# A change to a kernel

A Trainium2 kernel in raw Bass. Each change is traced through the code before it is run; then its result is given, and at the end why.

## The inputs

From the reference program:

~~~python
kernel_name = 'mk_adaln_ffn_d1_seqx_r4_d19bf0'
~~~

The reference program's inputs, by name, type and shape:

~~~text
x: float32 [128, 64, 1024]
itok_B_8_3872: int32 [128]
L0_cond_log_dt: float32 [64]
L0_cond_C: float32 [64, 64, 2]
L0_cond_log_A_real: float32 [64, 64]
L0_cond_A_imag: float32 [64, 64]
L0_cond_D: float32 [64]
L0_ffn_W_base: float32 [1024, 1024]
L0_ffn_b_base: float32 [1024]
L0_ffn_W_router: float32 [8, 1024]
L0_ffn_A: float32 [8, 16, 1024]
L0_ffn_B: float32 [8, 1024, 16]
~~~

## The kernel

This version passes the check below. Parts that the changes do not touch are left out, as marked.

~~~python
from contextlib import ExitStack
import math
import numpy as np
import concourse.bass as bass
from concourse import mybir
F32 = mybir.dt.float32
F32R = mybir.dt.float32r
I32 = mybir.dt.int32
AX_X = mybir.AxisListType.X
ALU = mybir.AluOpType
ACT = mybir.ActivationFunctionType
P = 128
BANK = 512
MAGIC = 1.5 * 2.0 ** 23
LOG2E = 1.0 / math.log(2.0)
LN2_HI = 0.693359375
LN2_LO = math.log(2.0) - LN2_HI
TWO_PI_1 = 6.28125
TWO_PI_2 = math.floor((2 * math.pi - TWO_PI_1) * 2.0 ** 20) / 2.0 ** 20
TWO_PI_3 = 2 * math.pi - TWO_PI_1 - TWO_PI_2
PI_BELOW = 3.1415925
def s4d_lora_ffn(nc, x, lengths, log_dt, C, log_A_real, A_imag, D, W_base, b_base, W_router, A_lora, B_lora, out):
    B, H, L = x.shape
    N = A_imag.shape[1]
    E, R, _ = A_lora.shape
    O = W_base.shape[0]
    ER = E * R
    NC = L // P
    HALF = NC // 2
    HC = HALF * P
    assert B == P and ER == P and 2 * N == P and HC == BANK and O == L and H % 4 == 0
    SCALING = 32.0 / R
    COLS = O + ER + E
    SEG = [0, 388, 776, COLS]
    LSEG = [0, 388, 776, O]
    A0, R0 = O - SEG[2], O + ER - SEG[2]
    HP = H // 2
    NV = NC - 1
    UNROLL = 4
    GP = UNROLL // 2
    NPOS = P + 1
    LAM_RE, FCOL, LAM_IM = P, NPOS, 2 * NPOS
    TROW = 2 * NPOS + 2
    KROW = 2 * P
    ROUTE_STEPS, GEN_STEPS, TAB_STEPS, KSUM_STEPS = 10, 6, 6, 2
    STATE_STEPS = 2 * (NV - 1)
    tab_dram = nc.dram_tensor("tab_dram", [H, P, TROW], F32, kind="Internal")
    k_dram = nc.dram_tensor("k_dram", [H, 2, KROW], F32, kind="Internal")
    with ExitStack() as ctx:
        def sb(name, shape, dt=F32):
            return ctx.enter_context(nc.sbuf_tensor(name, shape, dt))
        def sem(name):
            return ctx.enter_context(nc.semaphore(name))
# ... lines 54 to 64 left out
        pos = sb("pos", [P, NPOS])
        parity = sb("parity", [P, 2])
        signs = sb("signs", [P, 2, GP])
        coef = sb("coef", [P, 5, HP])
        d_rows = sb("d_rows", [2, HP])
        x_slot = sb("x_slot", [P, UNROLL, L])
        xm = sb("xm", [P, L])
        u_hi = sb("u_hi", [P, 2, NC, P], F32R)
        u_lo = sb("u_lo", [P, 2, NC, P], F32R)
# ... lines 74 to 77 left out
        toep = sb("toep", [P, UNROLL, 2, P], F32R)
        g_hi = sb("g_hi", [P, P], F32R)
        g_lo = sb("g_lo", [P, P], F32R)
        f_hi = sb("f_hi", [P, 2, P], F32R)
        f_lo = sb("f_lo", [P, 2, P], F32R)
        state = sb("state", [P, NV, P])
        cross = sb("cross", [P, P])
        s_hi = sb("s_hi", [P, NV, P], F32R)
        s_lo = sb("s_lo", [P, NV, P], F32R)
# ... lines 87 to 90 left out
        before = sb("before", [P, E, E])
# ... lines 92 to 98 left out
        cur = sb("cur", [P, 5, GP])
        theta = sb("theta", [P, GP, NPOS])
        turns = sb("turns", [P, GP, NPOS])
        decay = sb("decay", [P, GP, NPOS])
# ... lines 103 to 106 left out
        comb = sb("comb", [P, 2, GP, TROW])
        k_full = sb("k_full", [2, GP, P])
        k_split = sb("k_split", [2, 2, GP, P], F32R)
# ... lines 110 to 123 left out
        def bank(name):
            return ctx.enter_context(nc.psum_tensor(name, [P, BANK], F32))
        ps_base = [bank(f"ps_base{s}") for s in range(3)]
        ps_y = [bank(f"ps_y{s}") for s in range(2)]
        ps_u = [bank(f"ps_u{s}") for s in range(2)]
        ps_h = bank("ps_h")
        params_in = sem("params_in")
        lens_in = sem("lens_in")
        bias_in = sem("bias_in")
        d_in = sem("d_in")
# ... lines 134 to 150 left out
        cur_ready = sem("cur_ready")
        gen_chain = sem("gen_chain")
        angle_ready = sem("angle_ready")
        decay_arg = sem("decay_arg")
        sincos_ready = sem("sincos_ready")
        tab_chain = sem("tab_chain")
        comb_ready = sem("comb_ready")
        tab_stored = sem("tab_stored")
        k_summed = sem("k_summed")
        ksum_chain = sem("ksum_chain")
        k_ready = sem("k_ready")
        k_stored = sem("k_stored")
        x_loaded = [sem(f"x_loaded{i}") for i in range(UNROLL)]
        tab_loaded = [sem(f"tab_loaded{i}") for i in range(UNROLL)]
        toep_loaded = [sem(f"toep_loaded{i}") for i in range(UNROLL)]
# ... lines 166 to 173 left out
        gf_lo_ready = sem("gf_lo_ready")
        v_done = sem("v_done")
        v_copied = sem("v_copied")
# ... lines 177 to 179 left out
        s_lo_ready = sem("s_lo_ready")
        conv_done = sem("conv_done")
# ... lines 182 to 194 left out
        NB = O // P
# ... lines 196 to 198 left out
        B_UNIT = len(units)
        NUNITS = B_UNIT + 3
# ... lines 201 to 203 left out
        def weight_unit(pe, u):
            if u >= 4:
                pe.wait_ge(wt_lo_ready, u - 3)
            dst = unit_bank[u % 4]
            if u < B_UNIT:
                blk, _, c0 = units[u]
                pe.wait_ge(stage_in[blk % 4], 16 * (blk // 4 + 1))
                for k in range(HALF):
                    mm = pe.transpose(dst[:, k * P:(k + 1) * P], stage[:, blk % 4, (c0 + k) * P:(c0 + k + 1) * P],
                                      ident[:])
            elif u < B_UNIT + 2:
                pe.wait_ge(stage_in[b_slot], 16 * (len(blocks) // 4) + 16 * E)
                for k in range(HALF):
                    c = (u - B_UNIT) * HALF + k
                    mm = pe.transpose(dst[:, k * P:(k + 1) * P], stage[:, b_slot, c * P:(c + 1) * P], ident[:])
            else:
                pe.wait_ge(router_in, 16)
                for c in range(NC):
                    mm = pe.transpose(dst[:, c * E:(c + 1) * E], router_stage[:, c * P:(c + 1) * P], ident[0:E, 0:E])
            mm.then_inc(wt_turned, 1)
        def unit_views(u):
            src = unit_bank[u % 4]
            if u < B_UNIT:
                _, col, c0 = units[u]
                return (src[:].rearrange("p (c n) -> p c n", c=HALF), w_hi[:, c0:c0 + HALF, col:col + P],
                        w_lo[:, c0:c0 + HALF, col:col + P], 1.0)
            if u < B_UNIT + 2:
                at = (u - B_UNIT) * HC
                return src[:], b2_hi[:, at:at + HC], b2_lo[:, at:at + HC], SCALING
            return (src[:, 0:NC * E].rearrange("p (c n) -> p c n", c=NC), w_hi[:, :, O + ER:COLS],
                    w_lo[:, :, O + ER:COLS], 1.0)
        def tab_source(h):
            return tab_dram[h, :, 0:TROW - 1]
        def toeplitz_source(h):
            return bass.AP(k_dram, h * (2 * KROW) + 1, [[1, P], [KROW, 2], [1, P]])
        xm_reversed = bass.AP(xm, P - 1, [[L, P], [P, NC], [-1, P]])
        chunked = "p (c n) -> p c n"
        block = ctx.enter_context(nc.Block())
        @block.sync
        def _(sp):
            def load_tab(h, j):
                sp.dma_start(tab[:, j, 0:TROW - 1], tab_source(h)).then_inc(tab_loaded[j], 16)
            def load_toep(h, j):
                sp.dma_start(toep[:, j, :, :].bitcast(F32), toeplitz_source(h)).then_inc(toep_loaded[j], 16)
# ... lines 248 to 300 left out
            def head(i, j, g=None, last=False):
                if j == 1 and not last:
                    store_tables(g)
                if not last or j + 3 < UNROLL:
                    load_tab(i + 3, (j + 3) % UNROLL)
                if j == 2 and not last:
                    store_k(g)
                if not last or j + 2 < UNROLL:
                    load_toep(i + 2, (j + 2) % UNROLL)
                for s in range(3):
                    sp.wait_ge(out_ready[s], i + 1)
                sp.dma_start(out[:, i, :], x_slot[:, j, :]).then_inc(stored[j], 16)
# ... lines 313 to 323 left out
        def _(pool):
            count = [0]
            def link(ins):
                count[0] += 1
                ins.then_inc(pool_chain, 1)
                pool.wait_ge(pool_chain, count[0])
            def iota(dst, pattern, base=0, channel=0):
                return pool.iota(dst, pattern, base=base, channel_multiplier=channel,
                                 allow_small_or_imprecise_dtypes=True)
# ... lines 333 to 356 left out
            def mask_x(i, j, loads):
                pool.wait_ge(x_loaded[j], loads)
                pool.tensor_tensor(xm_reversed, x_slot[:, j, :].rearrange(chunked, c=NC),
                                   mask_rows[:].rearrange(chunked, c=NC), ALU.mult).then_inc(x_masked, 1)
                pool.wait_ge(x_masked, i + 1)
                pool.tensor_tensor(x_slot[:, j, :], x_slot[:, j, :], bias_rows[:], ALU.add).then_inc(x_biased, 1)
            def over_pairs(q):
                return cur[:, q, :].unsqueeze(2).broadcast_to([P, GP, NPOS])
            def decay_argument(g):
                pool.wait_ge(cur_ready, g + 1)
                pool.tensor_tensor(decay[:], over_pairs(0), pos[:].unsqueeze(1).broadcast_to([P, GP, NPOS]),
                                   ALU.mult).then_inc(decay_arg, 1)
            def tables(g, first=False):
                done = [0]
                def then(ins):
                    done[0] += 1
                    ins.then_inc(tab_chain, 1)
                    pool.wait_ge(tab_chain, TAB_STEPS * g + done[0])
                if not first:
                    pool.wait_ge(tab_stored, 64 * g)
                    pool.wait_ge(k_summed, g)
                pool.wait_ge(sincos_ready, 3 * g + 3)
                e_re, e_im = comb[:, 0, :, 0:NPOS], comb[:, 1, :, 0:NPOS]
                f_re, f_im = comb[:, 0, :, FCOL:FCOL + NPOS], comb[:, 1, :, FCOL:FCOL + NPOS]
                pool.tensor_tensor(e_im, decay[:], sines[:], ALU.mult)
                then(pool.tensor_tensor(e_re, decay[:], cosines[:], ALU.mult))
                pool.tensor_tensor(term_a[:], e_re, over_pairs(2), ALU.mult)
                then(pool.tensor_tensor(term_b[:], e_im, over_pairs(3), ALU.mult))
                then(pool.tensor_tensor(f_re, term_a[:], term_b[:], ALU.subtract))
                pool.tensor_tensor(term_a[:], e_im, over_pairs(4), ALU.mult)
                then(pool.tensor_tensor(term_b[:], e_re, over_pairs(3), ALU.mult))
                then(pool.tensor_tensor(f_im, term_a[:], term_b[:], ALU.subtract))
                then(pool.tensor_tensor(comb[:, :, :, LAM_IM], comb[:, 1, :, P].unsqueeze(1).broadcast_to([P, 2, GP]),
                                        signs[:], ALU.mult))
                assert done[0] == TAB_STEPS
                pool.tensor_tensor(comb[:, 1, :, LAM_RE], comb[:, 0, :, LAM_RE], signs[:, 0, :],
                                   ALU.mult).then_inc(comb_ready, 1)
# ... lines 394 to 401 left out
            with pool.Fori(0, H // UNROLL - 1) as t:
                for j in range(UNROLL):
                    i = UNROLL * t + j
                    if j == 0:
                        decay_argument(t + 1)
                    if j == 1:
                        tables(t + 1)
                    pool.wait_ge(u_turned, 2 * i + 6)
                    mask_x(i + 3, (j + 3) % UNROLL, 16 * t + 16 + 16 * ((j + 3) // UNROLL))
            i = H - UNROLL
            pool.wait_ge(u_turned, 2 * i + 6)
            mask_x(i + 3, UNROLL - 1, 16 * (H // UNROLL))
        @block.scalar
        def _(act):
            def weight_high(u):
                act.wait_ge(wt_turned, u + 1)
                src, hi, _, factor = unit_views(u)
                act.activation(hi, src, ACT.Copy, scale=factor).then_inc(wt_hi_ready, 1)
            def group_functions(g):
                act.wait_ge(angle_ready, 2 * g + 1)
                act.activation(sines[:], theta[:], ACT.Sin).then_inc(sincos_ready, 1)
                act.wait_ge(angle_ready, 2 * g + 2)
                act.activation(cosines[:], turns[:], ACT.Sin, scale=-1.0, bias=half_pi[:]).then_inc(sincos_ready, 1)
                act.wait_ge(decay_arg, g + 1)
                act.activation(decay[:], decay[:], ACT.Exp).then_inc(sincos_ready, 1)
            def split_u(i, j):
                for half in range(2):
                    act.wait_ge(u_turned, 2 * i + half + 1)
                    c = slice(half * HALF, (half + 1) * HALF)
                    act.activation(u_hi[:, j % 2, c, :], ps_u[half][:].rearrange(chunked, c=HALF),
                                   ACT.Copy).then_inc(u_hi_ready, 1)
            def split_gf(i, j):
                act.wait_ge(g_turned, i + 1)
                act.activation(g_hi[:], ps_h[:, 0:P], ACT.Copy).then_inc(gf_hi_ready, 1)
                act.activation(f_hi[:, j % 2, :], tab[:, j % UNROLL, FCOL + 1:FCOL + NPOS],
                               ACT.Copy).then_inc(gf_hi_ready, 1)
            def copy_v(i):
                act.wait_ge(v_done, i + 1)
                act.activation(state[:, 0:HALF, :], ps_u[0][:].rearrange(chunked, c=HALF), ACT.Copy)
                act.activation(state[:, HALF:NV, :], ps_u[1][:, 0:(NV - HALF) * P].rearrange(chunked, c=NV - HALF),
                               ACT.Copy).then_inc(v_copied, 1)
# ... lines 443 to 450 left out
            def split_state(i, half):
                a, b = (0, HALF - 1) if half == 0 else (HALF - 1, NV)
                act.wait_ge(state_chain, STATE_STEPS * i + 2 * (b - 1))
                act.activation(s_hi[:, a:b, :], state[:, a:b, :], ACT.Copy).then_inc(s_hi_ready, 1)
            def states(i, j, half):
                for c in ((1, 2) if half == 0 else range(3, NV)):
                    cross_terms(i, j, c)
                split_state(i, half)
            def split_y(i, half):
                act.wait_ge(y_masked, 2 * i + half + 1)
                c = slice(half * HALF, (half + 1) * HALF)
                act.activation(y_hi[:, c, :], ym[:, c, :], ACT.Copy).then_inc(y_hi_ready, 1)
# ... lines 463 to 466 left out
            act.activation(small[4][:, 0:N], small[2][:, 0:N], ACT.Sin, scale=0.5).then_inc(half_sin, 1)
            act.activation(small[5][:, 0:N], small[3][:, 0:N], ACT.Sin, scale=-0.5,
                           bias=half_pi[0:H, :]).then_inc(half_sin, 1)
            group_functions(0)
            for u in range(UNITS_1, UNITS_2):
                weight_high(u)
            split_u(0, 0)
            act.wait_ge(tab_loaded[0], 16)
            split_gf(0, 0)
            act.wait_ge(pad_stored, 16)
# ... lines 477 to 481 left out
            split_u(1, 1)
            act.wait_ge(tab_loaded[1], 16)
            split_gf(1, 1)
            split_y(0, 0)
            split_y(0, 1)
            copy_v(1)
            def head(i, j, t=None, ahead1=True, ahead2=True):
                if ahead1:
                    states(i + 1, j + 1, 0)
                if ahead2:
                    split_u(i + 2, j + 2)
                    k = (j + 2) % UNROLL
                    loads = 16 * (H // UNROLL) if t is None else 16 * t + 16 + 16 * ((j + 2) // UNROLL)
                    act.wait_ge(tab_loaded[k], loads)
                    act.wait_ge(conv_done, 2 * i + 2)
                    split_gf(i + 2, j + 2)
                if ahead1:
                    states(i + 1, j + 1, 1)
                act.wait_ge(below_ready, i + 1)
                act.activation(weight[:], below[:], ACT.Exp).then_inc(weight_ready, 1)
                if ahead2:
                    act.wait_ge(s_lo_ready, 2 * i + 4)
                    copy_v(i + 2)
                act.wait_ge(hw_turned, i + 1)
                act.activation(hwt_hi[:], ps_h[:, 0:P], ACT.Copy).then_inc(hwt_hi_ready, 1)
                if ahead1:
                    split_y(i + 1, 0)
                    split_y(i + 1, 1)
                if j == 0 and t is not None:
                    group_functions(t + 1)
            with act.Fori(0, H // UNROLL - 1) as t:
                for j in range(UNROLL):
                    head(UNROLL * t + j, j, t)
            for i in range(H - UNROLL, H):
                head(i, i % UNROLL, None, i + 1 < H, i + 2 < H)
        @block.vector
        def _(dve):
            count = [0]
            def link(ins):
                count[0] += 1
                ins.then_inc(dve_chain, 1)
                dve.wait_ge(dve_chain, count[0])
            def ts(o, i, s1, s2, op0, op1):
                link(dve.tensor_scalar(o, i, s1, s2, op0, op1))
            def tt(o, a, b, op):
                link(dve.tensor_tensor(o, a, b, op))
            def stt(o, a, s, b, op0, op1):
                link(dve.scalar_tensor_tensor(out=o, in0=a, scalar=s, in1=b, op0=op0, op1=op1))
# ... lines 530 to 545 left out
            def reduce_angle(then, r, q):
                then(dve.tensor_scalar(q, r, 1 / (2 * math.pi), MAGIC, ALU.mult, ALU.add))
                then(dve.tensor_scalar(q, q, -MAGIC, None, ALU.add, ALU.bypass))
                for part in (TWO_PI_1, TWO_PI_2, TWO_PI_3):
                    then(dve.scalar_tensor_tensor(out=r, in0=q, scalar=-part, in1=r, op0=ALU.mult, op1=ALU.add))
            def magnitude(dst, src):
                return dve.scalar_tensor_tensor(out=dst, in0=src, scalar=-1.0, in1=src, op0=ALU.mult, op1=ALU.max)
            def group_angles(g, first=False):
                done = [0]
                def then(ins):
                    done[0] += 1
                    ins.then_inc(gen_chain, 1)
                    dve.wait_ge(gen_chain, GEN_STEPS * g + done[0])
                if not first:
                    dve.wait_ge(comb_ready, g)
                dve.tensor_copy(cur[:], coef[:, :, bass.ds(GP * g, GP)]).then_inc(cur_ready, 1)
                dve.wait_ge(cur_ready, g + 1)
                then(dve.tensor_tensor(theta[:], cur[:, 1, :].unsqueeze(2).broadcast_to([P, GP, NPOS]),
                                       pos[:].unsqueeze(1).broadcast_to([P, GP, NPOS]), ALU.mult))
                reduce_angle(then, theta[:], turns[:])
                dve.tensor_scalar(theta[:], theta[:], -PI_BELOW, PI_BELOW, ALU.max,
                                  ALU.min).then_inc(angle_ready, 1)
                dve.wait_ge(angle_ready, 2 * g + 1)
                magnitude(turns[:], theta[:]).then_inc(angle_ready, 1)
                assert done[0] == GEN_STEPS
            def split_k(g):
                dve.wait_ge(k_summed, g + 1)
                dve.tensor_copy(k_full[:], ps_u[0][0:2, 0:GP * P].rearrange(chunked, c=GP)).then_inc(ksum_chain, 1)
                dve.wait_ge(ksum_chain, KSUM_STEPS * g + 1)
                dve.tensor_tensor(k_full[:, :, 0], k_full[:, :, 0], d_rows[:, bass.ds(GP * g, GP)],
                                  ALU.add).then_inc(ksum_chain, 1)
                dve.wait_ge(ksum_chain, KSUM_STEPS * g + 2)
                dve.tensor_copy(k_split[:, 0, :, :], k_full[:]).then_inc(k_ready, 1)
                dve.wait_ge(k_ready, 2 * g + 1)
                dve.tensor_tensor(k_split[:, 1, :, :], k_full[:], k_split[:, 0, :, :].bitcast(F32),
                                  ALU.subtract).then_inc(k_ready, 1)
            def weight_low(u):
                dve.wait_ge(wt_hi_ready, u + 1)
                src, hi, lo, factor = unit_views(u)
                dve.scalar_tensor_tensor(out=lo, in0=src, scalar=factor, in1=hi.bitcast(F32),
                                         op0=ALU.mult, op1=ALU.subtract).then_inc(wt_lo_ready, 1)
            def split_u(i, j):
                for half in range(2):
                    dve.wait_ge(u_hi_ready, 2 * i + half + 1)
                    c = slice(half * HALF, (half + 1) * HALF)
                    dve.tensor_tensor(u_lo[:, j % 2, c, :], ps_u[half][:].rearrange(chunked, c=HALF),
                                      u_hi[:, j % 2, c, :].bitcast(F32), ALU.subtract).then_inc(u_lo_ready, 1)
            def split_gf(i, j):
                dve.wait_ge(gf_hi_ready, 2 * i + 2)
                dve.tensor_tensor(g_lo[:], ps_h[:, 0:P], g_hi[:].bitcast(F32), ALU.subtract).then_inc(gf_lo_ready, 1)
                dve.tensor_tensor(f_lo[:, j % 2, :], tab[:, j % UNROLL, FCOL + 1:FCOL + NPOS],
                                  f_hi[:, j % 2, :].bitcast(F32), ALU.subtract).then_inc(gf_lo_ready, 1)
            def states(i, j, half):
                for c in ((1, 2) if half == 0 else range(3, NV)):
                    at = STATE_STEPS * i + 2 * (c - 1)
                    if c == 1:
                        dve.wait_ge(v_copied, i + 1)
                    else:
                        dve.wait_ge(state_chain, at)
                    dve.scalar_tensor_tensor(out=state[:, c, :], in0=state[:, c - 1, :],
                                             scalar=tab[:, j % UNROLL, LAM_RE:LAM_RE + 1], in1=state[:, c, :],
                                             op0=ALU.mult, op1=ALU.add).then_inc(state_chain, 1)
                    dve.wait_ge(state_chain, at + 1)
                    dve.wait_ge(cross_ready, (NV - 1) * i + c)
                    dve.tensor_tensor(state[:, c, :], state[:, c, :], cross[:], ALU.add).then_inc(state_chain, 1)
                a, b = (0, HALF - 1) if half == 0 else (HALF - 1, NV)
                dve.wait_ge(s_hi_ready, 2 * i + half + 1)
                dve.tensor_tensor(s_lo[:, a:b, :], state[:, a:b, :], s_hi[:, a:b, :].bitcast(F32),
                                  ALU.subtract).then_inc(s_lo_ready, 1)
            def mask_y(i, half):
                dve.wait_ge(conv_done, 2 * i + half + 1)
                c = slice(half * HALF, (half + 1) * HALF)
                dve.tensor_tensor(ym[:, c, :], ps_y[half][:].rearrange(chunked, c=HALF),
                                  mask_cols[:, c, :], ALU.mult).then_inc(y_masked, 1)
            def split_y(i, half):
                dve.wait_ge(y_hi_ready, 2 * i + half + 1)
                c = slice(half * HALF, (half + 1) * HALF)
                dve.tensor_tensor(y_lo[:, c, :], ym[:, c, :], y_hi[:, c, :].bitcast(F32),
                                  ALU.subtract).then_inc(y_lo_ready, 1)
            def route(i):
                done = [0]
                def then(ins):
                    done[0] += 1
                    ins.then_inc(route_chain, 1)
                    dve.wait_ge(route_chain, ROUTE_STEPS * i + done[0])
# ... lines 631 to 648 left out
            def split_hw(i):
                dve.wait_ge(hwt_hi_ready, i + 1)
                dve.tensor_tensor(hwt_lo[:], ps_h[:, 0:P], hwt_hi[:].bitcast(F32),
                                  ALU.subtract).then_inc(hwt_lo_ready, 1)
            def sum_out(i, j):
                dve.wait_ge(x_biased, i + 1)
                for s_ in range(3):
                    dve.wait_ge(lora_done, 3 * i + s_ + 1)
                    a, b = LSEG[s_], LSEG[s_ + 1]
                    dve.tensor_tensor(x_slot[:, j, a:b], ps_base[s_][:, 0:b - a], x_slot[:, j, a:b],
                                      ALU.add).then_inc(out_ready[s_], 1)
# ... lines 660 to 708 left out
            turned = ps_h[:, 0:5 * H].rearrange("p (k h two) -> p k h two", k=5, two=2)
            dve.tensor_copy(coef[0:N, :, :], turned[0:N, :, :, 0]).then_inc(coef_ready, 1)
            dve.tensor_copy(coef[N:P, :, :], turned[N:P, :, :, 1]).then_inc(coef_ready, 1)
            dve.wait_ge(coef_ready, 2)
            dve.wait_ge(const_ready, 6)
            group_angles(0, first=True)
            for u in range(UNITS_1, UNITS_2):
                weight_low(u)
            dve.wait_ge(d_in, 16)
            split_k(0)
            split_u(0, 0)
            split_gf(0, 0)
            states(0, 0, 0)
# ... lines 722 to 728 left out
            split_y(0, 0)
            mask_y(0, 1)
            split_y(0, 1)
            def head(i, j, t=None, ahead1=True, ahead2=True):
                if j == 2 and t is not None:
                    split_k(t + 1)
                if ahead1:
                    states(i + 1, j + 1, 0)
                if ahead2:
                    split_u(i + 2, j + 2)
                    split_gf(i + 2, j + 2)
                if ahead1:
                    states(i + 1, j + 1, 1)
                route(i)
                if j == 0 and t is not None:
                    group_angles(t + 1)
                split_hw(i)
                if ahead1:
                    mask_y(i + 1, 0)
                    split_y(i + 1, 0)
                    mask_y(i + 1, 1)
                sum_out(i, j)
                if ahead1:
                    split_y(i + 1, 1)
            with dve.Fori(0, H // UNROLL - 1) as t:
                for j in range(UNROLL):
                    head(UNROLL * t + j, j, t)
            for i in range(H - UNROLL, H):
                head(i, i % UNROLL, None, i + 1 < H, i + 2 < H)
        @block.tensor
        def _(pe):
            def turn_x(i):
                pe.wait_ge(x_masked, i + 1)
                for half in range(2):
                    for k in range(HALF):
                        c = half * HALF + k
                        mm = pe.transpose(ps_u[half][:, k * P:(k + 1) * P], xm[:, c * P:(c + 1) * P], ident[:])
                    mm.then_inc(u_turned, 1)
            def turn_g(i, j, loads):
                pe.wait_ge(tab_loaded[j % UNROLL], loads)
                pe.transpose(ps_h[:, 0:P], tab[:, j % UNROLL, 0:P], ident[:]).then_inc(g_turned, 1)
            def input_product(i, j):
                pe.wait_ge(u_lo_ready, 2 * i + 2)
                pe.wait_ge(gf_lo_ready, 2 * i + 2)
                for half in range(2):
                    a, b = half * HALF, min((half + 1) * HALF, NV)
                    for n, (g, u) in enumerate(((g_hi, u_hi), (g_hi, u_lo), (g_lo, u_hi))):
                        mm = pe.matmul(ps_u[half][:, 0:(b - a) * P], g[:], u[:, j % 2, a:b, :],
                                       start=(n == 0), stop=(n == 2))
                mm.then_inc(v_done, 1)
            def conv(i, j, loads):
                pe.wait_ge(toep_loaded[j % UNROLL], loads)
                for half in range(2):
                    c = slice(half * HALF, (half + 1) * HALF)
                    for n, (part, u) in enumerate(((0, u_hi), (0, u_lo), (1, u_hi))):
                        pe.matmul(ps_y[half][:], toep[:, j % UNROLL, part, :], u[:, j % 2, c, :],
                                  start=(n == 0), stop=False)
                    a, b = (0, HALF - 1) if half == 0 else (HALF - 1, NV)
                    pe.wait_ge(s_lo_ready, 2 * i + half + 1)
                    for n, (f, s) in enumerate(((f_hi, s_hi), (f_hi, s_lo), (f_lo, s_hi))):
                        mm = pe.matmul(ps_y[half][:, BANK - (b - a) * P:BANK], f[:, j % 2, :], s[:, a:b, :],
                                       start=False, stop=(n == 2))
                    mm.then_inc(conv_done, 1)
            def linear(chunks, pieces):
                for s in pieces:
                    for c in chunks:
                        for n, (y, w) in enumerate(((y_hi, w_hi), (y_hi, w_lo), (y_lo, w_hi))):
                            mm = pe.matmul(ps_base[s][:, 0:SEG[s + 1] - SEG[s]], y[:, c, :],
                                           w[:, c, SEG[s]:SEG[s + 1]], start=(c == 0 and n == 0),
                                           stop=(c == NC - 1 and n == 2))
                return mm
            def linear_start(i, first=False):
                pe.wait_ge(y_lo_ready, 2 * i + 1)
                for s in range(3):
                    if not first:
                        pe.wait_ge(out_ready[s], i)
                    linear(range(2), [s])
            def turn_hw(i):
                pe.wait_ge(hw_ready, i + 1)
                pe.transpose(ps_h[:, 0:P], hw[:].rearrange("p e r -> p (e r)"), ident[:]).then_inc(hw_turned, 1)
            def lora(i):
                pe.wait_ge(hwt_lo_ready, i + 1)
                for s in range(3):
                    a, b = LSEG[s], LSEG[s + 1]
                    for n, (h, w) in enumerate(((hwt_hi, b2_hi), (hwt_hi, b2_lo), (hwt_lo, b2_hi))):
                        mm = pe.matmul(ps_base[s][:, 0:b - a], h[:], w[:, a:b], start=False, stop=(n == 2),
                                       skip_group_check=True)
                    mm.then_inc(lora_done, 1)
            def sum_k(g):
                pe.wait_ge(comb_ready, g + 1)
                pe.matmul(ps_u[0][0:2, 0:GP * P], parity[:], comb[:, 0, :, FCOL:FCOL + P], start=True,
                          stop=True).then_inc(k_summed, 1)
            pe.wait_ge(const_ready, 1)
            for u in range(UNITS_1):
                weight_unit(pe, u)
            pe.wait_ge(nat_ready, 1)
            for k in range(5):
                mm = pe.transpose(ps_h[:, k * H:(k + 1) * H], nat[:, k, :, :].rearrange("h two n -> h (two n)"),
                                  ident[0:H, 0:H])
            mm.then_inc(nat_turned, 1)
            for u in range(UNITS_1, UNITS_2):
                weight_unit(pe, u)
            pe.wait_ge(const_ready, 6)
            sum_k(0)
            pe.wait_ge(k_ready, 2)
            turn_x(0)
            turn_g(0, 0, 16)
            input_product(0, 0)
            for u in range(UNITS_2, NUNITS):
                weight_unit(pe, u)
            pe.wait_ge(wt_lo_ready, NUNITS)
            pe.wait_ge(v_copied, 1)
            turn_x(1)
            turn_g(1, 1, 16)
            conv(0, 0, 16)
            input_product(1, 1)
            linear_start(0, first=True)
            def head(i, j, t=None, ahead1=True, ahead2=True):
                groups = H // UNROLL if t is None else t + 1
                if ahead2:
                    pe.wait_ge(v_copied, i + 2)
                    if j == 2 and t is not None:
                        pe.wait_ge(k_ready, 2 * t + 4)
                    turn_x(i + 2)
                    turn_g(i + 2, j + 2, 16 * groups + (16 * ((j + 2) // UNROLL) if t is not None else 0))
                linear(range(2, HALF), range(3))
                pe.wait_ge(y_lo_ready, 2 * i + 2)
                linear(range(HALF, NC), [2]).then_inc(h_done, 1)
                if ahead2:
                    input_product(i + 2, j + 2)
                linear(range(HALF, NC), [0, 1])
                turn_hw(i)
                if ahead1:
                    conv(i + 1, j + 1, 16 * groups + (16 * ((j + 1) // UNROLL) if t is not None else 0))
                lora(i)
                if j == 1 and t is not None:
                    pe.wait_ge(v_copied, i + 3)
                    sum_k(t + 1)
                if ahead1:
                    linear_start(i + 1)
            with pe.Fori(0, H // UNROLL - 1) as t:
                for j in range(UNROLL):
                    head(UNROLL * t + j, j, t)
            for i in range(H - UNROLL, H):
                head(i, i % UNROLL, None, i + 1 < H, i + 2 < H)
_INS = ['x', 'itok_B_8_3872', 'L0_cond_log_dt', 'L0_cond_C', 'L0_cond_log_A_real', 'L0_cond_A_imag', 'L0_cond_D',
        'L0_ffn_W_base', 'L0_ffn_b_base', 'L0_ffn_W_router', 'L0_ffn_A', 'L0_ffn_B']
def kernel(**inputs):
    import concourse.bacc as _bacc
    from concourse.bass_utils import run_bass_kernel_spmd as _run
    nc = _bacc.Bacc("TRN2", target_bir_lowering=False, num_devices=1)
    arrays, args = {}, []
    for name in _INS:
        a = np.ascontiguousarray(inputs[name])
        arrays[f"in_{name}_dram"] = a
        args.append(nc.dram_tensor(f"in_{name}_dram", a.shape, mybir.dt.from_np(a.dtype), kind="ExternalInput").ap())
    args.append(nc.dram_tensor("out_0_dram", inputs['x'].shape, F32, kind="ExternalOutput").ap())
    s4d_lora_ffn(nc, *args)
    r = _run(nc, [arrays], core_ids=[0])
    return r.results[0]["out_0_dram"]
~~~

## The check

Each version is built for the chip and then run in the instruction-level simulator with its race detector on. The run must end, and the outputs must be finite and agree with the reference within bounds. A version can fail by a data race, a semaphore race, a deadlock, NaN or inf, wrong values, a read of memory that it has not written, or a refusal by the build. The simulator fills memory that was never written with NaN and refuses most reads of bytes that still belong to an earlier tile. The race detector takes semaphore waits and drains, with what follows from them, as order. Queue order serves between TensorE's matmuls and transposes, except in the row-tile case below; on another engine it does not order a compute instruction's write after an earlier compute instruction's read, whatever the distance. It also counts as data races, when nothing orders them, two engines on one PSUM bank and 32-partition quadrant, reads included; two matmuls from different row tiles of one tiling mode into one bank and quadrant; and two Pool instructions in which different Q7 cores both read or both write the same 16 partitions, the cores being counted from each operand's start partition. A wait on an engine's compute instruction covers its earlier compute instructions. Most reads of SBUF or PSUM bytes last written under another tensor's name are refused, padding included.

## Change 1, to the kernel above

~~~diff
--- before.py
+++ after.py
@@ -44,6 +44,9 @@
     KROW = 2 * P
     ROUTE_STEPS, GEN_STEPS, TAB_STEPS, KSUM_STEPS = 10, 6, 6, 2
     STATE_STEPS = 2 * (NV - 1)
+    ANGLE_STEPS, K_STEPS = 9, 4
+    ANGLES_AT = ((), (0, 1), (2,), (3,), (4,), (5,), (6, 7))
+    K_AT = ((), (), (), (0,), (1,), (2,), (3,))
     tab_dram = nc.dram_tensor("tab_dram", [H, P, TROW], F32, kind="Internal")
     k_dram = nc.dram_tensor("k_dram", [H, 2, KROW], F32, kind="Internal")
     with ExitStack() as ctx:
@@ -127,6 +130,7 @@
         ps_y = [bank(f"ps_y{s}") for s in range(2)]
         ps_u = [bank(f"ps_u{s}") for s in range(2)]
         ps_h = bank("ps_h")
+        k_bank = ps_h[0:2, P:P + GP * P]
         params_in = sem("params_in")
         lens_in = sem("lens_in")
         bias_in = sem("bias_in")
@@ -236,6 +240,8 @@
             return tab_dram[h, :, 0:TROW - 1]
         def toeplitz_source(h):
             return bass.AP(k_dram, h * (2 * KROW) + 1, [[1, P], [KROW, 2], [1, P]])
+        def i_left(i, ahead):
+            return not isinstance(i, int) or i + ahead < H
         xm_reversed = bass.AP(xm, P - 1, [[L, P], [P, NC], [-1, P]])
         chunked = "p (c n) -> p c n"
         block = ctx.enter_context(nc.Block())
@@ -404,10 +410,10 @@
                     i = UNROLL * t + j
                     if j == 0:
                         decay_argument(t + 1)
-                    if j == 1:
-                        tables(t + 1)
                     pool.wait_ge(u_turned, 2 * i + 6)
                     mask_x(i + 3, (j + 3) % UNROLL, 16 * t + 16 + 16 * ((j + 3) // UNROLL))
+                    if j == 0:
+                        tables(t + 1)
             i = H - UNROLL
             pool.wait_ge(u_turned, 2 * i + 6)
             mask_x(i + 3, UNROLL - 1, 16 * (H // UNROLL))
@@ -417,13 +423,14 @@
                 act.wait_ge(wt_turned, u + 1)
                 src, hi, _, factor = unit_views(u)
                 act.activation(hi, src, ACT.Copy, scale=factor).then_inc(wt_hi_ready, 1)
-            def group_functions(g):
+            def group_decay(g):
+                act.wait_ge(decay_arg, g + 1)
+                act.activation(decay[:], decay[:], ACT.Exp).then_inc(sincos_ready, 1)
+            def group_sincos(g):
                 act.wait_ge(angle_ready, 2 * g + 1)
                 act.activation(sines[:], theta[:], ACT.Sin).then_inc(sincos_ready, 1)
                 act.wait_ge(angle_ready, 2 * g + 2)
                 act.activation(cosines[:], turns[:], ACT.Sin, scale=-1.0, bias=half_pi[:]).then_inc(sincos_ready, 1)
-                act.wait_ge(decay_arg, g + 1)
-                act.activation(decay[:], decay[:], ACT.Exp).then_inc(sincos_ready, 1)
             def split_u(i, j):
                 for half in range(2):
                     act.wait_ge(u_turned, 2 * i + half + 1)
@@ -467,7 +474,8 @@
             act.activation(small[4][:, 0:N], small[2][:, 0:N], ACT.Sin, scale=0.5).then_inc(half_sin, 1)
             act.activation(small[5][:, 0:N], small[3][:, 0:N], ACT.Sin, scale=-0.5,
                            bias=half_pi[0:H, :]).then_inc(half_sin, 1)
-            group_functions(0)
+            group_sincos(0)
+            group_decay(0)
             for u in range(UNITS_1, UNITS_2):
                 weight_high(u)
             split_u(0, 0)
@@ -485,35 +493,39 @@
             split_y(0, 0)
             split_y(0, 1)
             copy_v(1)
-            def head(i, j, t=None, ahead1=True, ahead2=True):
-                if ahead1:
+            act.wait_ge(conv_done, 2)
+            split_u(2, 2)
+            act.wait_ge(tab_loaded[2], 16)
+            split_gf(2, 2)
+            def head(i, j, t=None):
+                if i_left(i, 1):
                     states(i + 1, j + 1, 0)
-                if ahead2:
-                    split_u(i + 2, j + 2)
-                    k = (j + 2) % UNROLL
-                    loads = 16 * (H // UNROLL) if t is None else 16 * t + 16 + 16 * ((j + 2) // UNROLL)
-                    act.wait_ge(tab_loaded[k], loads)
-                    act.wait_ge(conv_done, 2 * i + 2)
-                    split_gf(i + 2, j + 2)
-                if ahead1:
                     states(i + 1, j + 1, 1)
                 act.wait_ge(below_ready, i + 1)
                 act.activation(weight[:], below[:], ACT.Exp).then_inc(weight_ready, 1)
-                if ahead2:
+                if j == 0 and t is not None:
+                    group_decay(t + 1)
+                if i_left(i, 2):
                     act.wait_ge(s_lo_ready, 2 * i + 4)
                     copy_v(i + 2)
+                if j == 0 and t is not None:
+                    group_sincos(t + 1)
                 act.wait_ge(hw_turned, i + 1)
                 act.activation(hwt_hi[:], ps_h[:, 0:P], ACT.Copy).then_inc(hwt_hi_ready, 1)
-                if ahead1:
+                if i_left(i, 1):
                     split_y(i + 1, 0)
                     split_y(i + 1, 1)
-                if j == 0 and t is not None:
-                    group_functions(t + 1)
+                if i_left(i, 3):
+                    act.wait_ge(conv_done, 2 * i + 4)
+                    split_u(i + 3, j + 3)
+                    loads = 16 * (H // UNROLL) if t is None else 16 * t + 16 + 16 * ((j + 3) // UNROLL)
+                    act.wait_ge(tab_loaded[(j + 3) % UNROLL], loads)
+                    split_gf(i + 3, j + 3)
             with act.Fori(0, H // UNROLL - 1) as t:
                 for j in range(UNROLL):
                     head(UNROLL * t + j, j, t)
             for i in range(H - UNROLL, H):
-                head(i, i % UNROLL, None, i + 1 < H, i + 2 < H)
+                head(i, i % UNROLL)
         @block.vector
         def _(dve):
             count = [0]
@@ -550,35 +562,48 @@
                     then(dve.scalar_tensor_tensor(out=r, in0=q, scalar=-part, in1=r, op0=ALU.mult, op1=ALU.add))
             def magnitude(dst, src):
                 return dve.scalar_tensor_tensor(out=dst, in0=src, scalar=-1.0, in1=src, op0=ALU.mult, op1=ALU.max)
-            def group_angles(g, first=False):
-                done = [0]
-                def then(ins):
-                    done[0] += 1
-                    ins.then_inc(gen_chain, 1)
-                    dve.wait_ge(gen_chain, GEN_STEPS * g + done[0])
-                if not first:
-                    dve.wait_ge(comb_ready, g)
-                dve.tensor_copy(cur[:], coef[:, :, bass.ds(GP * g, GP)]).then_inc(cur_ready, 1)
-                dve.wait_ge(cur_ready, g + 1)
-                then(dve.tensor_tensor(theta[:], cur[:, 1, :].unsqueeze(2).broadcast_to([P, GP, NPOS]),
-                                       pos[:].unsqueeze(1).broadcast_to([P, GP, NPOS]), ALU.mult))
-                reduce_angle(then, theta[:], turns[:])
-                dve.tensor_scalar(theta[:], theta[:], -PI_BELOW, PI_BELOW, ALU.max,
-                                  ALU.min).then_inc(angle_ready, 1)
-                dve.wait_ge(angle_ready, 2 * g + 1)
-                magnitude(turns[:], theta[:]).then_inc(angle_ready, 1)
-                assert done[0] == GEN_STEPS
-            def split_k(g):
-                dve.wait_ge(k_summed, g + 1)
-                dve.tensor_copy(k_full[:], ps_u[0][0:2, 0:GP * P].rearrange(chunked, c=GP)).then_inc(ksum_chain, 1)
-                dve.wait_ge(ksum_chain, KSUM_STEPS * g + 1)
-                dve.tensor_tensor(k_full[:, :, 0], k_full[:, :, 0], d_rows[:, bass.ds(GP * g, GP)],
-                                  ALU.add).then_inc(ksum_chain, 1)
-                dve.wait_ge(ksum_chain, KSUM_STEPS * g + 2)
-                dve.tensor_copy(k_split[:, 0, :, :], k_full[:]).then_inc(k_ready, 1)
-                dve.wait_ge(k_ready, 2 * g + 1)
-                dve.tensor_tensor(k_split[:, 1, :, :], k_full[:], k_split[:, 0, :, :].bitcast(F32),
-                                  ALU.subtract).then_inc(k_ready, 1)
+            def angle_step(g, n, first=False):
+                wide = [P, GP, NPOS]
+                if 1 < n < 8:
+                    dve.wait_ge(gen_chain, GEN_STEPS * g + n - 1)
+                if n == 0:
+                    if not first:
+                        dve.wait_ge(comb_ready, g)
+                    dve.tensor_copy(cur[:], coef[:, :, bass.ds(GP * g, GP)]).then_inc(cur_ready, 1)
+                elif n == 1:
+                    dve.wait_ge(cur_ready, g + 1)
+                    dve.tensor_tensor(theta[:], cur[:, 1, :].unsqueeze(2).broadcast_to(wide),
+                                      pos[:].unsqueeze(1).broadcast_to(wide), ALU.mult).then_inc(gen_chain, 1)
+                elif n == 2:
+                    dve.tensor_scalar(turns[:], theta[:], 1 / (2 * math.pi), MAGIC, ALU.mult,
+                                      ALU.add).then_inc(gen_chain, 1)
+                elif n == 3:
+                    dve.tensor_scalar(turns[:], turns[:], -MAGIC, None, ALU.add, ALU.bypass).then_inc(gen_chain, 1)
+                elif n < 7:
+                    part = (TWO_PI_1, TWO_PI_2, TWO_PI_3)[n - 4]
+                    dve.scalar_tensor_tensor(out=theta[:], in0=turns[:], scalar=-part, in1=theta[:], op0=ALU.mult,
+                                             op1=ALU.add).then_inc(gen_chain, 1)
+                elif n == 7:
+                    dve.tensor_scalar(theta[:], theta[:], -PI_BELOW, PI_BELOW, ALU.max,
+                                      ALU.min).then_inc(angle_ready, 1)
+                else:
+                    dve.wait_ge(angle_ready, 2 * g + 1)
+                    magnitude(turns[:], theta[:]).then_inc(angle_ready, 1)
+            def k_step(g, n):
+                if n == 0:
+                    dve.wait_ge(k_summed, g + 1)
+                    dve.tensor_copy(k_full[:], k_bank.rearrange(chunked, c=GP)).then_inc(ksum_chain, 1)
+                elif n == 1:
+                    dve.wait_ge(ksum_chain, KSUM_STEPS * g + 1)
+                    dve.tensor_tensor(k_full[:, :, 0], k_full[:, :, 0], d_rows[:, bass.ds(GP * g, GP)],
+                                      ALU.add).then_inc(ksum_chain, 1)
+                elif n == 2:
+                    dve.wait_ge(ksum_chain, KSUM_STEPS * g + 2)
+                    dve.tensor_copy(k_split[:, 0, :, :], k_full[:]).then_inc(k_ready, 1)
+                else:
+                    dve.wait_ge(k_ready, 2 * g + 1)
+                    dve.tensor_tensor(k_split[:, 1, :, :], k_full[:], k_split[:, 0, :, :].bitcast(F32),
+                                      ALU.subtract).then_inc(k_ready, 1)
             def weight_low(u):
                 dve.wait_ge(wt_hi_ready, u + 1)
                 src, hi, lo, factor = unit_views(u)
@@ -595,7 +620,7 @@
                 dve.tensor_tensor(g_lo[:], ps_h[:, 0:P], g_hi[:].bitcast(F32), ALU.subtract).then_inc(gf_lo_ready, 1)
                 dve.tensor_tensor(f_lo[:, j % 2, :], tab[:, j % UNROLL, FCOL + 1:FCOL + NPOS],
                                   f_hi[:, j % 2, :].bitcast(F32), ALU.subtract).then_inc(gf_lo_ready, 1)
-            def states(i, j, half):
+            def states(i, j, half, g=None):
                 for c in ((1, 2) if half == 0 else range(3, NV)):
                     at = STATE_STEPS * i + 2 * (c - 1)
                     if c == 1:
@@ -605,6 +630,12 @@
                     dve.scalar_tensor_tensor(out=state[:, c, :], in0=state[:, c - 1, :],
                                              scalar=tab[:, j % UNROLL, LAM_RE:LAM_RE + 1], in1=state[:, c, :],
                                              op0=ALU.mult, op1=ALU.add).then_inc(state_chain, 1)
+                    if g is not None and j == 1:
+                        for n in ANGLES_AT[c]:
+                            angle_step(g, n)
+                    if g is not None and j == 3:
+                        for n in K_AT[c]:
+                            k_step(g, n)
                     dve.wait_ge(state_chain, at + 1)
                     dve.wait_ge(cross_ready, (NV - 1) * i + c)
                     dve.tensor_tensor(state[:, c, :], state[:, c, :], cross[:], ALU.add).then_inc(state_chain, 1)
@@ -711,11 +742,13 @@
             dve.tensor_copy(coef[N:P, :, :], turned[N:P, :, :, 1]).then_inc(coef_ready, 1)
             dve.wait_ge(coef_ready, 2)
             dve.wait_ge(const_ready, 6)
-            group_angles(0, first=True)
+            for n in range(ANGLE_STEPS):
+                angle_step(0, n, first=True)
             for u in range(UNITS_1, UNITS_2):
                 weight_low(u)
             dve.wait_ge(d_in, 16)
-            split_k(0)
+            for n in range(K_STEPS):
+                k_step(0, n)
             split_u(0, 0)
             split_gf(0, 0)
             states(0, 0, 0)
@@ -729,32 +762,33 @@
             split_y(0, 0)
             mask_y(0, 1)
             split_y(0, 1)
-            def head(i, j, t=None, ahead1=True, ahead2=True):
-                if j == 2 and t is not None:
-                    split_k(t + 1)
-                if ahead1:
-                    states(i + 1, j + 1, 0)
-                if ahead2:
-                    split_u(i + 2, j + 2)
-                    split_gf(i + 2, j + 2)
-                if ahead1:
-                    states(i + 1, j + 1, 1)
+            split_u(2, 2)
+            split_gf(2, 2)
+            def head(i, j, t=None):
+                g = None if t is None else t + 1
+                if i_left(i, 1):
+                    states(i + 1, j + 1, 0, g)
+                    states(i + 1, j + 1, 1, g)
+                if j == 0 and t is not None:
+                    angle_step(t + 1, 8)
                 route(i)
-                if j == 0 and t is not None:
-                    group_angles(t + 1)
+                if i_left(i, 1):
+                    mask_y(i + 1, 0)
                 split_hw(i)
-                if ahead1:
-                    mask_y(i + 1, 0)
+                if i_left(i, 1):
+                    mask_y(i + 1, 1)
                     split_y(i + 1, 0)
-                    mask_y(i + 1, 1)
                 sum_out(i, j)
-                if ahead1:
+                if i_left(i, 1):
                     split_y(i + 1, 1)
+                if i_left(i, 3):
+                    split_u(i + 3, j + 3)
+                    split_gf(i + 3, j + 3)
             with dve.Fori(0, H // UNROLL - 1) as t:
                 for j in range(UNROLL):
                     head(UNROLL * t + j, j, t)
             for i in range(H - UNROLL, H):
-                head(i, i % UNROLL, None, i + 1 < H, i + 2 < H)
+                head(i, i % UNROLL)
         @block.tensor
         def _(pe):
             def turn_x(i):
@@ -776,19 +810,17 @@
                         mm = pe.matmul(ps_u[half][:, 0:(b - a) * P], g[:], u[:, j % 2, a:b, :],
                                        start=(n == 0), stop=(n == 2))
                 mm.then_inc(v_done, 1)
-            def conv(i, j, loads):
-                pe.wait_ge(toep_loaded[j % UNROLL], loads)
-                for half in range(2):
-                    c = slice(half * HALF, (half + 1) * HALF)
-                    for n, (part, u) in enumerate(((0, u_hi), (0, u_lo), (1, u_hi))):
-                        pe.matmul(ps_y[half][:], toep[:, j % UNROLL, part, :], u[:, j % 2, c, :],
-                                  start=(n == 0), stop=False)
-                    a, b = (0, HALF - 1) if half == 0 else (HALF - 1, NV)
-                    pe.wait_ge(s_lo_ready, 2 * i + half + 1)
-                    for n, (f, s) in enumerate(((f_hi, s_hi), (f_hi, s_lo), (f_lo, s_hi))):
-                        mm = pe.matmul(ps_y[half][:, BANK - (b - a) * P:BANK], f[:, j % 2, :], s[:, a:b, :],
-                                       start=False, stop=(n == 2))
-                    mm.then_inc(conv_done, 1)
+            def conv(i, j, half):
+                c = slice(half * HALF, (half + 1) * HALF)
+                for n, (part, u) in enumerate(((0, u_hi), (0, u_lo), (1, u_hi))):
+                    pe.matmul(ps_y[half][:], toep[:, j % UNROLL, part, :], u[:, j % 2, c, :],
+                              start=(n == 0), stop=False)
+                a, b = (0, HALF - 1) if half == 0 else (HALF - 1, NV)
+                pe.wait_ge(s_lo_ready, 2 * i + half + 1)
+                for n, (f, s) in enumerate(((f_hi, s_hi), (f_hi, s_lo), (f_lo, s_hi))):
+                    mm = pe.matmul(ps_y[half][:, BANK - (b - a) * P:BANK], f[:, j % 2, :], s[:, a:b, :],
+                                   start=False, stop=(n == 2))
+                mm.then_inc(conv_done, 1)
             def linear(chunks, pieces):
                 for s in pieces:
                     for c in chunks:
@@ -816,7 +848,7 @@
                     mm.then_inc(lora_done, 1)
             def sum_k(g):
                 pe.wait_ge(comb_ready, g + 1)
-                pe.matmul(ps_u[0][0:2, 0:GP * P], parity[:], comb[:, 0, :, FCOL:FCOL + P], start=True,
+                pe.matmul(k_bank, parity[:], comb[:, 0, :, FCOL:FCOL + P], start=True,
                           stop=True).then_inc(k_summed, 1)
             pe.wait_ge(const_ready, 1)
             for u in range(UNITS_1):
@@ -830,8 +862,8 @@
                 weight_unit(pe, u)
             pe.wait_ge(const_ready, 6)
             sum_k(0)
-            pe.wait_ge(k_ready, 2)
             turn_x(0)
+            pe.wait_ge(k_ready, 1)
             turn_g(0, 0, 16)
             input_product(0, 0)
             for u in range(UNITS_2, NUNITS):
@@ -840,37 +872,47 @@
             pe.wait_ge(v_copied, 1)
             turn_x(1)
             turn_g(1, 1, 16)
-            conv(0, 0, 16)
+            pe.wait_ge(toep_loaded[0], 16)
+            conv(0, 0, 0)
+            conv(0, 0, 1)
             input_product(1, 1)
+            pe.wait_ge(v_copied, 2)
+            turn_x(2)
+            turn_g(2, 2, 16)
             linear_start(0, first=True)
-            def head(i, j, t=None, ahead1=True, ahead2=True):
-                groups = H // UNROLL if t is None else t + 1
-                if ahead2:
-                    pe.wait_ge(v_copied, i + 2)
-                    if j == 2 and t is not None:
-                        pe.wait_ge(k_ready, 2 * t + 4)
-                    turn_x(i + 2)
-                    turn_g(i + 2, j + 2, 16 * groups + (16 * ((j + 2) // UNROLL) if t is not None else 0))
-                linear(range(2, HALF), range(3))
+            def head(i, j, t=None):
+                def loads(ahead):
+                    return 16 * (H // UNROLL) if t is None else 16 * t + 16 + 16 * ((j + ahead) // UNROLL)
+                linear(range(2, HALF), [0])
+                if j == 2 and t is not None:
+                    pe.wait_ge(gf_lo_ready, 2 * i + 6)
+                    sum_k(t + 1)
+                linear(range(2, HALF), [1, 2])
                 pe.wait_ge(y_lo_ready, 2 * i + 2)
                 linear(range(HALF, NC), [2]).then_inc(h_done, 1)
-                if ahead2:
+                if i_left(i, 2):
                     input_product(i + 2, j + 2)
                 linear(range(HALF, NC), [0, 1])
+                if i_left(i, 1):
+                    pe.wait_ge(toep_loaded[(j + 1) % UNROLL], loads(1))
+                    conv(i + 1, j + 1, 0)
+                if j == 2 and t is not None:
+                    pe.wait_ge(k_ready, 2 * t + 3)
                 turn_hw(i)
-                if ahead1:
-                    conv(i + 1, j + 1, 16 * groups + (16 * ((j + 1) // UNROLL) if t is not None else 0))
+                if i_left(i, 1):
+                    conv(i + 1, j + 1, 1)
                 lora(i)
-                if j == 1 and t is not None:
+                if i_left(i, 3):
                     pe.wait_ge(v_copied, i + 3)
-                    sum_k(t + 1)
-                if ahead1:
+                    turn_x(i + 3)
+                    turn_g(i + 3, j + 3, loads(3))
+                if i_left(i, 1):
                     linear_start(i + 1)
             with pe.Fori(0, H // UNROLL - 1) as t:
                 for j in range(UNROLL):
                     head(UNROLL * t + j, j, t)
             for i in range(H - UNROLL, H):
-                head(i, i % UNROLL, None, i + 1 < H, i + 2 < H)
+                head(i, i % UNROLL)
 _INS = ['x', 'itok_B_8_3872', 'L0_cond_log_dt', 'L0_cond_C', 'L0_cond_log_A_real', 'L0_cond_A_imag', 'L0_cond_D',
         'L0_ffn_W_base', 'L0_ffn_b_base', 'L0_ffn_W_router', 'L0_ffn_A', 'L0_ffn_B']
 def kernel(**inputs):
~~~

### Trace

1. Hunks in order.
- Constants: ANGLE_STEPS, K_STEPS, ANGLES_AT, K_AT (7 entries each).
- `k_bank = ps_h[0:2, P:P+GP*P]`, columns 128..383; it replaces ps_u[0] for the kernel sums. `i_left` added.
- Pool: `tables(t+1)` moves from j==1 to j==0, after mask_x.
- ACT: group_functions split into group_decay and group_sincos; split_u/split_gf run three ahead, at the end of head; the prologue gains item 2.
- DVE: group_angles and split_k become angle_step and k_step inside states; mask_y, split_hw, split_y reordered; split_u/split_gf three ahead.
- PE: conv split by half, conv half 0 before turn_hw; turn_x/turn_g three ahead; sum_k at j==2 into k_bank.

2. Indices. HC = 4*128 = 512, so HALF = 4, NC = 8, NV = 7; c runs 1..6 and both tuples cover it. GP = 2, so k_bank is [2, 256] inside the 512-column bank. The matmul and the DVE read are legal for PSUM, with fp32 output. `i_left` gives True for register expressions: the loop's largest i is H-5, so i+3 = H-2. Unrolled head H-4 gives H-1 and H-3 stops. Every item is turned once.

3. Does sum_k collide on ps_h? In head i, j==2, the last ps_h use is turn_g(i+2), issued in head i-1. ACT reads it, then DVE. `pe.wait_ge(gf_lo_ready, 2*i+6)` equals 2(i+2)+2, both DVE increments of item i+2, and DVE had waited on both ACT ones. hwt reads of item i-1 ended before `lora(i-1)` passed hwt_lo_ready. At startup comb_ready 1 follows the coef copies. The write is ordered.

4. Who overwrites ps_h while DVE reads k_bank? The next writer is turn_hw(i), behind `pe.wait_ge(k_ready, 2*t+3)`. With g = t+1 that is 2g+1, the increment of k_step 2, later than k_step 0 through ksum_chain. At startup `k_ready, 1` precedes turn_g(0), while turn_x(0) writes only ps_u. start=True clears written bits of quadrant 0 of ps_h, but that bank holds only transposes and this closed group; the Trainium skill's PSUM page limits the clearing to the bank and the quadrants written. Nothing is lost.

5. Can the new k waits lock? DVE head 4t+2 calls states(i+1, 3); at c=3 it waits k_summed t+2. PE needs comb_ready t+2 (Pool, j==0) and the gf_lo count from DVE's previous head. Before sum_k only linear piece 0 runs, with no wait. Then k_step 1, 2 at c=4, 5 release PE before turn_hw. conv(i+1, 0), which precedes that wait, needs s_lo_ready 2i+3 from the first half of states. No cycle.

6. Angles. Step 1 waits cur_ready g+1; steps 2..7 wait 6g+n-1. Steps 1..6 add six, GEN_STEPS, so step 7 waits 6g+6. Step 8 waits angle_ready 2g+1 before overwriting turns; its step-6 reader is covered by step 7's wait. Is old cur, theta or turns still in use? Step 0 waits comb_ready g, which Pool gives after sincos_ready 3g and its own reads. Closed for t=0 (g=1, comb_ready 1) and for the last t.

7. ACT head 0: below_ready, weight Exp, then group_decay waits decay_arg t+2. Pool gives it on cur_ready, set at c=1 of states, and its previous mask_x waits only turn_x(i+1). group_sincos waits step 8, which DVE issues before route; route's weight_ready comes before group_decay. The changed order inside sincos_ready is harmless: Pool waits the total 3g+3, and the decay argument has its own wait.

8. Tables at j==0: `tab_stored, 64*g` and `k_summed, g` guard comb; sum_k(g-1) was at the previous j==2. Pool does mask_x(i+3) first, which PE's turn_x(i+3) of this head needs. mask_x(i+4) follows tables, whose inputs come from ACT and DVE head 0. SP's store_tables for head 1 then gets its tables, and load_tab feeds turn_g(i+3) of head 1. store_tables, store_k and the x reload are partly left out; the printed order gives no cycle.

9. Load counts. Slot (j+3)%4 expects 16t+16+16*((j+3)//4): t=0, j=0 is slot 3, 16; j=1 is slot 0, 32; the tail is 16*(H/4). SP head i loads item i+3, so item 2 belongs to its prologue, matching `tab_loaded[2], 16`.

10. Double buffers u and f: item i+3 shares parity with i+1. ACT waits `conv_done, 2*i+4`, both halves of conv(i+1), before either split. DVE's u_lo and f_lo follow u_hi_ready and gf_hi_ready. g_hi was read by input_product(i+2); ACT's copy_v waited v_done i+3. In the prologue item 2 waits conv_done 2. Ordered.

11. ps_u: input_product(i+2) waits u_lo_ready 2i+6 before overwriting the transposes; turn_x(i+3) waits v_copied i+3. copy_v(i+2) waits s_lo_ready 2i+4 before writing state. Startup waits v_copied 2 before turn_x(2). Closed.

12. conv(i+1, 0) comes earlier. Its ps_y[0] was read by mask_y(i, 0), covered by y_lo_ready 2i+2 in the same head. mask_y(i+1, 0) overwrites ym, read by split_y(i, 0) on ACT and DVE: those reads precede y_lo_ready, PE's wait, conv_done 2i+3 and DVE's wait. y_hi is rewritten after y_masked, hence after conv and all of linear(i). A wait on a PE matmul covers earlier ones: the skill's TensorE page has matmuls complete in program order.

13. DVE reorder: mask_y(i+1, 0) before split_hw needs conv half 0, which precedes turn_hw. mask_y(i+1, 1) needs conv half 1, after turn_hw and before lora, and lora waits only split_hw. sum_out follows lora. PE's later turn_x(i+3) may wait on Pool while DVE completes sum_out. No cycle.

14. k_split rewrite: k_step 2 of group g follows the earlier store through SP, toep_loaded, conv_done of items DVE has already masked.

15. cross_terms and route are partly left out; their counters and per-engine order are unchanged. The s_hi rewrite in states(i+1) follows ACT's split_y(i, 1), thus conv_done 2i+2.

16. No fault found. The riskiest new access is sum_k into ps_h, closed by `pe.wait_ge(gf_lo_ready, 2 * i + 6)` before it and `pe.wait_ge(k_ready, 2 * t + 3)` after it. The forecast is a pass, with remaining doubt on the omitted lines.

Verdict before the run: it passes the check (chance of passing: 86 in 100).

### Result

The version passed the check.

## Why change 1 passed

A near version failed with a data race:

~~~text
RaceCondition: Single-core race (core 0)
READ(turns) without proper synchronization with prior op WRITE(turns) which is DVE instruction #78, but this READ is only synchronized with DVE instructions through #77.
Prior Instruction I-1201 : DVE TensorScalarPtr wait:S[gen_chain]>=1 out=[dt.float32@turns_set:[[258, 128], [1, 258]]] in=[dt.float32@theta_set:[[258, 128], [1, 258]], 0.15915494309189535, 12582912] op0=AluOpType.mult reverse0=False op1=AluOpType.add reverse1=False apply_transpose=False is_tensor_scalar_addr=False is_scalar_tensor_tensor=False is_tensor_tensor_scan=False negate_second_output=False  update:S[gen_chain]++1
[cut]
~~~

From that version to this one (the hunks that bear on the fault; 5 others are left out):

~~~diff
--- before.py
+++ after.py
@@ -565,6 +565,6 @@
             def angle_step(g, n, first=False):
                 wide = [P, GP, NPOS]
-                if n > 2:
-                    dve.wait_ge(gen_chain, GEN_STEPS * g + n - 2)
+                if 1 < n < 8:
+                    dve.wait_ge(gen_chain, GEN_STEPS * g + n - 1)
                 if n == 0:
                     if not first:
@@ -576,5 +576,4 @@
                                       pos[:].unsqueeze(1).broadcast_to(wide), ALU.mult).then_inc(gen_chain, 1)
                 elif n == 2:
-                    dve.wait_ge(gen_chain, GEN_STEPS * g + 1)
                     dve.tensor_scalar(turns[:], theta[:], 1 / (2 * math.pi), MAGIC, ALU.mult,
                                       ALU.add).then_inc(gen_chain, 1)
~~~

The easiest break is the DVE angle chain, where each step reads what the step before it wrote. `if 1 < n < 8:` with `GEN_STEPS * g + n - 1` keeps it right. Steps 1 to 6 each add one to gen_chain, so step n waits for the increment of step n-1: step 3 waits 6g+2 and step 7 waits 6g+6. Step 8 needs only `dve.wait_ge(angle_ready, 2 * g + 1)`.

The near version had `GEN_STEPS * g + n - 2` for n > 2. Step 3 then waited 6g+1, the count of step 1, while it read turns, which step 2 had just written. The message's prior instruction I-1201 is step 2 with g = 0: it waits gen_chain>=1, multiplies by 0.159 and adds 12582912. It is DVE #78, and the reader was ordered only through #77, likely the theta product. The reader is likely step 3.

The rule comes from the message, and the VectorE page agrees: the `DRAIN` emitted after every DVE op does not make a same-engine read after a write safe. In the prologue steps 2 and 3 run back to back, so nothing orders the read after the write there; whether a chip would return stale values for this full-tile read was not run. Inside states, state_chain waits stand between steps 2 and 3.

The trace in hindsight. The forecast was right. Step 6 decided it: it recounted steps 2..7 as waiting 6g+n-1, six increments, step 7 at 6g+6, and step 8 on angle_ready. No step's conclusion is demonstrably false, but step 7 says that Pool's previous mask_x waits only turn_x(i+1), while the printed mask_x also waits x_loaded[j]. The recounts hold: k_summed t+2, k_ready 2t+3 = 2g+1, gf_lo_ready 2i+6, conv_done 2i+4, s_lo_ready 2i+3 and the 16 and 32 loads.

Steps 8, 14 and 15 rest partly on left-out code (store_tables, store_k, cross_terms, route); the pass settles these for the checker only. Step 16 ranked sum_k as riskiest, while the run of the near version stopped in the angle chain that step 6 had closed.

To carry over. When a chain of dependent VectorE operations is cut into numbered steps with a computed semaphore target, check for each n that the target equals the count its direct producer leaves, especially where the steps run back to back in the prologue.
